# A change to a kernel

A Trainium2 kernel in raw Bass. Each change is traced through the code before it is run; then its result is given, and at the end why.

## The inputs

The reference program's inputs, by name, type and shape:

~~~text
x: float32 [2, 512, 1024]
ctx_4096: float32 [2, 1024, 1024]
L0_attn_attn_qkvw: float32 [1024, 3072]
L0_attn_attn_qkvb: float32 [3072]
L0_attn_attn_ow: float32 [1024, 1024]
L0_attn_attn_ob: float32 [1024]
L0_xattn_x1_scale: float32 [1]
L0_xattn_x1_zp: float32 [1]
L0_xattn_x2_scale: float32 [1]
L0_xattn_x2_zp: float32 [1]
L0_ffn_W_base: float32 [1024, 1024]
L0_ffn_b_base: float32 [1024]
L0_ffn_W_router: float32 [8, 1024]
L0_ffn_A: float32 [8, 16, 1024]
L0_ffn_B: float32 [8, 1024, 16]
~~~

## The kernel

This version passes the check below. Parts that the changes do not touch are left out, as marked.

~~~python
import concourse.bass as bass
from concourse import mybir
from concourse.alu_op_type import AluOpType as ALU
from contextlib import ExitStack
def decoder_layer(nc, xT, x, wqkv, qkvb, ow, ob, ctx_in, scales, wbT, bb, art, bt, out):
    f32, f32r, bf16, u32 = mybir.dt.float32, mybir.dt.float32r, mybir.dt.bfloat16, mybir.dt.uint32
    ACT = mybir.ActivationFunctionType
    AX = mybir.AxisListType.X
    P = 128
    H = x.shape[1]
    TOK = x.shape[0]
    NB = ctx_in.shape[0]
    S = TOK // NB
    KT = H // P
    HD = 32
    HPG = P // HD
    G = H // P
    QT = S // P
    NS = HPG * QT
    UNITS = G * NB
    SM_SCALE = float(HD) ** -0.5
    NE = 8
    ER = art.shape[2] - NE
    R = ER // NE
    SCALING = 32.0 / R
    EPS = 1e-5
    QMAX = 255.0
    MAGIC = 1.5 * 2.0 ** 23
    PACK_HI2, PACK_LO, SHIFT = HD, 2 * HD, 3 * HD
    NT = TOK // P
    PACK_INC = 6 * 16
    es = ExitStack()
    with es:
        KB = 1024
        base = 16512
        def at(name, off, shape, dt):
            return nc.alloc_sbuf_tensor_at(name, shape, dt, offset=base + int(off * KB))
# ... lines 38 to 40 left out
        w_hi = at("w_hi", 64, [P, 3, KT, P], f32r)
        w_lo = at("w_lo", 76, [P, 3, KT, P], f32r)
        w_raw = at("w_raw", 88, [P, 3, KT, P], f32)
        q_hi = at("q_hi", 100, [P, S], f32r)
        q_lo = at("q_lo", 102, [P, S], f32r)
        k_hi = at("k_hi", 104, [P, S], f32r)
        k_lo = at("k_lo", 106, [P, S], f32r)
        qp = at("qp", 108, [P, 2, HPG, S], f32r)
        kp = at("kp", 124, [P, 2, HPG, S], f32r)
# ... lines 50 to 62 stand in the diff
        c_q = at("c_q", 204, [P, H], bf16)
        m_col = at("m_col", 206, [P, NS], f32)
        sc = at("sc", 206.0625, [P, 12], f32)
        consts = at("consts", 206.125, [P, 4], f32)
# ... lines 67 to 71 left out
        rt = at("rt", 206.59375, [P, 40], f32)
# ... lines 73 to 94 left out
        bt_raw = at("bt_raw", 100, [P, H], f32)
        xb = at("xb", 180, [P, 2, H], f32)
# ... lines 97 to 121 stand in the diff
        wq_in = [es.enter_context(nc.semaphore(f"wq_in{half}")) for half in range(2)]
        w_first = [es.enter_context(nc.semaphore(f"w_first{n}")) for n in (1, 2)]
        by_parity = {n: [es.enter_context(nc.semaphore(f"{n}_{q}")) for q in range(2)]
                     for n in ("a_in", "xr_in", "x2_in", "x2_out", "o_out")}
        packed = [es.enter_context(nc.semaphore(f"packed{j}")) for j in range(HPG)]
# ... lines 127 to 137 left out
        def stages(s):
            if not isinstance(s, int):
                return True, True, True
# ... lines 141 to 146 stand in the diff
        def bank(i, lo=0, hi=512):
            return banks[i][:, lo:hi]
        @block.sync
        def _(sp):
# ... lines 151 to 153 left out
            for half in range(2):
                ks = slice(half * KT // 2, (half + 1) * KT // 2)
                sp.dma_start(w_raw[:, 0, ks], wqkv[0, :, 0, ks]).then_inc(wq_in[half], 16)
                if half == 0:
# ... lines 158 to 164 stand in the diff
                sp.dma_start(sc[:, n:n + 1], scales[n].rearrange("(a n) -> a n", a=1).to_broadcast([P, 1])).then_inc(sem["const_in"], 16)
            for k in range(KT):
                load_x(1, k)
            sp.dma_start(ob_sb[:, :], ob.rearrange("(a n) -> a n", a=1).to_broadcast([P, H])).then_inc(sem["const_w"], 16)
# ... lines 169 to 175 left out
                    sp.wait_ge(sem["st_mm"], NS * (s - 2) + QT * (j + 1))
                for dst, row, src in parts:
                    sp.dma_start(dst[row:row + HD, par, j, :].bitcast(f32), src[rows, :].bitcast(f32)).then_inc(packed[j], 16)
            def load_ow(h, projected):
                sp.wait_ge(sem["proj_done"], projected)
                for k in range(KT):
                    sp.dma_start(big_raw[:, k, h * S:(h + 1) * S], ow[k * P:(k + 1) * P, h * S:(h + 1) * S]).then_inc(big_in[h][k], 16)
            def load_c2(b):
                sp.wait_ge(sem["c2_out"], 16 * KT * (b + 1))
                sp.dma_start(c2[:, b], c2_d[b * KT:(b + 1) * KT].rearrange("k p n -> p k n")).then_inc(c2_in[b], 16)
# ... lines 186 to 191 stand in the diff
                    if not isinstance(s, int) or s >= 1:
                        wait_alone(sp, sem["ctxq_ok"], s)
                    sp.dma_start(c_raw[:, :], ctx_tiles[bass.ds(s, 1)].rearrange("a p n -> (a p) n")).then_inc(sem["ctxq_in"], 16)
                if proj and par == 0 and (not isinstance(s, int) or s < UNITS - 2):
                    if isinstance(s, int) and s == 0:
                        sp.wait_ge(sem["wq_lo"], 2)
                    wait_alone(sp, sem["w_split"], 3 * (g + 1) - 1)
                    sp.dma_start(w_raw[:].rearrange("p a k c -> p (a k c)"), wq_v[bass.ds(g + 1, 1)].rearrange("a p n -> (a p) n")).then_inc(sem["w_in"], 16)
                if isinstance(s, int) and s == UNITS - 1:
# ... lines 201 to 211 stand in the diff
                    if 2 not in early:
                        pack(s, par, 2, "q")
                if maxima:
                    sp.wait_ge(sem["m_ok"], s)
                    for half in range(2):
                        sp.dma_start(qp[SHIFT + half:SHIFT + half + 1, 1 - par, :, :].rearrange("a j (t q) -> a (j t) q", q=P).bitcast(f32),
                                     m_row[:, half, :].bitcast(f32)).then_inc(sem["shift_in"], 16)
                if isinstance(s, int) and s == UNITS - 1:
                    sp.wait_ge(sem["proj_done"], 3 * UNITS)
# ... lines 221 to 253 left out
                sp.wait_ge(sem["ctx_ok"], UNITS - 1 + q)
                sp.dma_start(cx_raw[:, q, KT - 1, :], ctxs[:, 0:P]).then_inc(sem["cx7_in"], 16)
            for j in range(HPG):
                sp.wait_ge(packed[j], PACK_INC * UNITS)
            sp.wait_ge(sem["ctx_out"], 16 * (UNITS - 3))
            load_first_tile(0)
            load_c2(1)
# ... lines 261 to 270 stand in the diff
            load_residual(1, 1, 0)
# ... lines 272 to 294 left out
                    sp.wait_ge(sem["xb_ok"], n - 1)
# ... lines 296 to 310 left out
                wait_alone(sp, sem["o_ok"], n + 1)
# ... lines 312 to 334 left out
        def _(pe):
            def split_mm(dst, lhs, rhs, k, last_k, first=None):
                for n, (a, b) in enumerate(((0, 0), (0, 1), (1, 0))):
# ... lines 338 to 353 stand in the diff
                cols = slice(par * S, (par + 1) * S)
# ... lines 355 to 360 stand in the diff
                        mm = nc.tensor.transpose(bank(PROJ0, t * P, (t + 1) * P), vT[:, t * P:(t + 1) * P], ident[:, :])
                    mm.then_inc(sem["vt_mm"], 1)
                def project(n):
                    piece, k = n // KT, n % KT
                    dst = bank(PROJ1 if piece != 1 else PROJ0)
                    if first and piece == 0 and k in (0, KT // 2):
                        pe.wait_ge(sem["wq_lo"], 1 + 2 * k // KT)
                    elif k == 0:
                        pe.wait_ge(sem["w_split"], 3 * g + piece)
                        if piece == 0 and not first:
                            pe.wait_ge(sem["vT_ok"], s)
                        if piece == 1 and not first:
                            pe.wait_ge(sem["v_ok"], s)
                        if piece == 2:
                            pe.wait_ge(sem["lo_ok"], 2 * s + 1)
                    if isinstance(s, int) and s < NB and piece == 0:
                        pe.wait_ge(sem["x_lo_ok"], s * KT + k + 1)
                    mm = split_mm(dst, (w_hi[:, piece, k, :], w_lo[:, piece, k, :]),
                                  (big_hi[:, k, cols], big_lo[:, k, cols]), k, KT - 1)
                    if k == KT - 1:
                        mm.then_inc(sem["proj_done"], 1)
                def score(n):
# ... lines 383 to 409 stand in the diff
                        pe.wait_ge(sem["ctx_ok"], s - 2)
                    for t in range(QT):
                        pe.wait_ge(sem["exp_ok"], NS * (s - 1) - QT + t + 1)
                        for j in range(HPG):
                            mm = nc.tensor.matmul(banks[context_bank(s - 2)][j * HD:(j + 1) * HD, :], v_nat[:, par, t, j * HD:(j + 1) * HD],
                                                  probs[:, j, t, :], start=(t == 0), stop=(t == QT - 1), skip_group_check=True)
                    mm.then_inc(sem["pv_mm"], 1)
                def last_steps():
                    sums = 0
# ... lines 419 to 430 stand in the diff
                                    pe.wait_ge(c2_in[sums // (2 * KT)], 16)
                                if sums == 2 * KT:
                                    pe.wait_ge(sem["ctx_ok"], UNITS - 1)
                                column_sums(sums // (2 * KT), sums % (2 * KT))
                                sums += 1
                    if maxima:
# ... lines 437 to 440 left out
                if not proj:
                    last_steps()
                    return
                done = 0
# ... lines 445 to 459 stand in the diff
                h, k = n // KT, n % KT
                mm = nc.tensor.matmul(bank(2 - 2 * b + h), onesb[:, :], c2[:, b, k, h * 512:(h + 1) * 512],
# ... lines 462 to 468 stand in the diff
                    pe.wait_ge(sem["cx_lo_ok"], n + 1)
# ... lines 470 to 473 left out
                elif not isinstance(n, int) or n >= 1:
                    pe.wait_ge(sem["r1_ok"], n)
                for k in range(KT):
                    if isinstance(n, int) and n < 2 and h == 0 and k == KT - 1:
# ... lines 478 to 485 stand in the diff
                                  (big_hi[:, k, h * 512:(h + 1) * 512], big_lo[:, k, h * 512:(h + 1) * 512]), k, KT - 1)
                mm.then_inc(sem["a_mm" if h else "a_half"], 1)
            def transpose_c1(m):
# ... lines 489 to 492 left out
                for k in range(KT):
                    mm = nc.tensor.transpose(c1p[:, k * P:(k + 1) * P], c1[:, k * P:(k + 1) * P], identb[:, :])
# ... lines 495 to 531 left out
                    pe.wait_ge(sem["hw_ok"], n)
# ... lines 533 to 539 left out
                        pe.wait_ge(sem["r3_ok"], n - 1)
# ... lines 541 to 552 left out
                pe.wait_ge(sem["hw_ok"], n + 1)
                if not isinstance(n, int) or n >= 1:
                    pe.wait_ge(sem["hwtlo_ok"], n)
# ... lines 556 to 559 left out
                nc.tensor.transpose(banks[5][:, 0:P], hw[:, :], ident[:, :]).then_inc(sem["hwt_mm"], 1)
            def experts(n, par, halves=(0, 1)):
                pe.wait_ge(sem["hwtlo_ok"], n + 1)
# ... lines 563 to 567 left out
                mm.then_inc(sem["c_mm" if h else "c_half"], 1)
# ... lines 569 to 589 left out
        def _(act):
            def split_x(b, ks):
                cols = slice(b * S, (b + 1) * S)
                for k in ks:
# ... lines 594 to 600 stand in the diff
                nc.scalar.activation(big_hi[:, k, cols], big_raw[:, k, cols], ACT.Identity).then_inc(sem["ow_hi"], 1)
# ... lines 602 to 631 stand in the diff
                    if prev:
                        wait_alone(act, sem["vt_mm"], s)
                    nc.scalar.activation(vT[:, :], bank(PROJ1), ACT.Identity,
                                         bias=bias[:, bass.ds(g, 1), 2:3].rearrange("p a b -> p (a b)")).then_inc(sem["vT_ok"], 1)
# ... lines 636 to 646 left out
                act.wait_ge(sem["st_mm"], NS * (UNITS - 1 + q))
# ... lines 648 to 739 left out
                act.wait_ge(sem["nm3"], n + 1)
                if not more:
                    nc.scalar.activation(r3[:, par, 0:512], r3[:, par, 0:512], ACT.Identity, scale=mv[:, 0, 2:3], bias=mv[:, 0, 3:4]).then_inc(sem["o_first"], 1)
                    return
                nc.scalar.activation(r3[:, par, :], r3[:, par, :], ACT.Identity, scale=mv[:, 0, 2:3], bias=mv[:, 0, 3:4]).then_inc(sem["o_ok"], 1)
# ... lines 745 to 752 left out
        def _(pool):
            def split_w(g_next, piece, done):
                if done is None:
                    pool.wait_ge(w_first[piece - 1], 16)
                else:
# ... lines 758 to 792 stand in the diff
                if proj:
                    wait_alone(pool, sem["ctxq_in"], 16 * (s + 1))
# ... lines 795 to 809 stand in the diff
            def residual(par, i):
                pool.wait_ge(by_parity["xr_in"][par], 16 * (i + 1))
                nc.gpsimd.tensor_tensor(xres[:, par, :], xres[:, par, :], ob_sb[:, :], ALU.add).then_inc(sem["xr_ok"], 1)
# ... lines 813 to 857 left out
                    pool.wait_ge(sem["r3_ok"], n - 1)
                nc.gpsimd.tensor_tensor(xb[:, par, :], x2s[:, par, :], bb_sb[:, :], ALU.add).then_inc(sem["xb_ok"], 1)
# ... lines 860 to 868 left out
        @block.vector
# ... lines 870 to 877 stand in the diff
                    if b == 0 and k in (0, 2):
                        split_wq(k // 2)
# ... lines 880 to 914 stand in the diff
                def low(piece):
                    dve.wait_ge(sem["hi_ok"], 2 * s + piece + 1)
                    hi, lo = ((q_hi, q_lo), (k_hi, k_lo))[piece]
                    nc.vector.scalar_tensor_tensor(lo[:, :], bank(PROJ1 if piece == 0 else PROJ0),
                                                   bias[:, bass.ds(g, 1), piece:piece + 1].rearrange("p a b -> p (a b)"),
                                                   hi[:, :].bitcast(f32), ALU.add, ALU.subtract).then_inc(sem["lo_ok"], 1)
# ... lines 921 to 925 left out
                def round_context():
                    dve.wait_ge(sem["ctxq_2"], s + 1)
                    nc.vector.tensor_scalar(c_q[:, :], c_raw[:, :], MAGIC, consts[:, 2:3], ALU.add, ALU.subtract).then_inc(sem["ctxq_ok"], 1)
                if maxima:
                    dve.wait_ge(sem["vt_mm"], s)
# ... lines 931 to 956 stand in the diff
                        dve.wait_ge(sem["shift_in"], 32 * (s - 1))
# ... lines 958 to 965 stand in the diff
            step(3, 1, 1)
# ... lines 967 to 972 left out
            def column_correction(b):
                dve.wait_ge(sem["cs_mm"], b + 1)
                for h in range(2):
                    last = nc.vector.tensor_scalar(corr[:, b, h * 512:(h + 1) * 512], bank(2 - 2 * b + h), sc[:, 9:10], sc[:, 5:6], ALU.mult, ALU.mult)
# ... lines 977 to 980 left out
            def split_last_group(q):
                dve.wait_ge(sem["cx7_hi"], q + 1)
                nc.vector.tensor_tensor(cx_lo[q][:, KT - 1, :], cx_raw[:, q, KT - 1, :], cx_hi[q][:, KT - 1, :].bitcast(f32), ALU.subtract).then_inc(sem["cx7_lo"], 1)
# ... lines 984 to 990 stand in the diff
            split_last_group(0)
# ... lines 992 to 1031 left out
                    dve.wait_ge(sem["c_mm"], n - 1)
# ... lines 1033 to 1035 left out
            def route(n):
# ... lines 1037 to 1040 left out
                nc.vector.max_index(ridx[:, :], rt[:, 0:8], logits).then_inc(sem["rv2"], 1)
                nc.vector.tensor_scalar(rt[:, 16:17], rt[:, 0:1], -1.0, None, ALU.mult).then_inc(sem["rv3"], 1)
# ... lines 1043 to 1060 stand in the diff
                    dve.wait_ge(sem["hwt_mm"], n)
                nc.vector.tensor_tensor(hw[:, :].rearrange("p (e r) -> p e r", r=R), banks[4][:, 0:ER].rearrange("p (e r) -> p e r", r=R),
                                        rt[:, 24:32].unsqueeze(2).to_broadcast([P, NE, R]), ALU.mult).then_inc(sem["hw_ok"], 1)
            def split_hw(n):
                dve.wait_ge(sem["hwt_mm"], n + 1)
                if not isinstance(n, int) or n >= 1:
                    dve.wait_ge(sem["c_mm"], n)
                nc.vector.tensor_copy(hwT_hi[:, :], banks[5][:, 0:P]).then_inc(sem["hwthi_ok"], 1)
                dve.wait_ge(sem["hwthi_ok"], n + 1)
                nc.vector.tensor_tensor(hwT_lo[:, :], banks[5][:, 0:P], hwT_hi[:, :].bitcast(f32), ALU.subtract).then_inc(sem["hwtlo_ok"], 1)
# ... lines 1071 to 1113 left out
            nc.vector.tensor_scalar(sc[:, 11:12], sc[:, 9:10], sc[:, 10:11], float(H), ALU.mult, ALU.mult).then_inc(sem["sc_ok"], 1)
            dve.wait_ge(sem["sc_ok"], 5)
# ... lines 1116 to 1137 left out
                    dve.wait_ge(sem["c_mm"], n + 1)
                dve.wait_ge(sem["xb_ok"], n + 1)
# ... lines 1140 to 1145 left out
                    last.then_inc(sem["r3_ok"], 1)
                    dve.wait_ge(sem["r3_ok"], n + 1)
                if not isinstance(n, int) or n >= 1:
                    dve.wait_ge(sem["o_ok"], n)
# ... lines 1150 to 1155 left out
                    dve.wait_ge(sem["c_mm" if h else "c_half"], n + 1 if h else 1)
                    nc.vector.tensor_tensor(r3[:, par, cols], bank(2 * par + h), xb[:, par, cols], ALU.add).then_inc(sem["r3_ok" if h else "r3_half"], 1)
                    dve.wait_ge(sem["r3_ok" if h else "r3_half"], n + 1 if h else 1)
                    last = nc.vector.bn_stats(st[:, 0, h, :], r3[:, par, cols])
                last.then_inc(sem["st3"], 1)
                aggregate(0, n + 1, "st3", "mv3", "ve3")
                minus_mean(0, n + 1, "rstd3", "nm3")
                dve.wait_ge(sem["nm3"], n + 1)
                nc.vector.tensor_scalar(r3[:, par, 512:1024], r3[:, par, 512:1024], mv[:, 0, 2:3], mv[:, 0, 3:4], ALU.mult, ALU.add).then_inc(sem["o_second"], 1)
# ... lines 1165 to 1175 left out
def kernel(x, ctx_4096, L0_attn_attn_qkvw, L0_attn_attn_qkvb, L0_attn_attn_ow, L0_attn_attn_ob,
# ... lines 1177 to 1181 left out
    P = 128
    B, S, H = x.shape
# ... lines 1184 to 1198 left out
    E, R, _ = L0_ffn_A.shape
# ... lines 1200 to 1208 left out
~~~

## The check

Each version is built for the chip and then run in the instruction-level simulator with its race detector on. The run must end, and the outputs must be finite and agree with the reference within bounds. A version can fail by a data race, a semaphore race, a deadlock, NaN or inf, wrong values, a read of memory that it has not written, or a refusal by the build. The simulator fills memory that was never written with NaN and refuses most reads of bytes that still belong to an earlier tile. The race detector takes semaphore waits and drains, with what follows from them, as order. Queue order serves between TensorE's matmuls and transposes, except in the row-tile case below; on another engine it does not order a compute instruction's write after an earlier compute instruction's read, whatever the distance. It also counts as data races, when nothing orders them, two engines on one PSUM bank and 32-partition quadrant, reads included; two matmuls from different row tiles of one tiling mode into one bank and quadrant; and two Pool instructions in which different Q7 cores both read or both write the same 16 partitions, the cores being counted from each operand's start partition. A wait on an engine's compute instruction covers its earlier compute instructions. Most reads of SBUF or PSUM bytes last written under another tensor's name are refused, padding included.

## Change 1, to the kernel above

~~~diff
--- before.py
+++ after.py
@@ -50,13 +50,14 @@
         probs = at("probs", 140, [P, HPG, QT, S], f32)
         v_nat = at("v_nat", 172, [P, 2, QT, P], f32)
         vT = at("vT", 176, [P, S], f32)
-        psumk = at("psumk", 178, [P, HPG, S], f32)
-        recip = at("recip", 186, [P, S], f32)
+        l_col = at("l_col", 178, [P, 2, NS], f32)
+        r_col = at("r_col", 178.125, [P, NS], f32)
+        r_row = at("r_row", 178.25, [NS, P], f32)
+        r_all = at("r_all", 186, [P, S], f32)
         ctxs = at("ctxs", 188, [P, S], f32)
         ident = at("ident", 190, [P, P], f32)
         identb = at("identb", 190.5, [P, P], bf16)
         m_row = at("m_row", 190.75, [NS, 2, P], f32r)
-        ones = at("ones", 191.75, [P, HD], f32)
         bias = at("bias", 191.875, [P, G, 3], f32)
         c_raw = at("c_raw", 192, [P, H], f32)
         ob_sb = at("ob_sb", 200, [P, H], f32)
@@ -97,25 +98,32 @@
         x2s = at("x2s", 192, [P, 2, H], f32)
         bb_sb = at("bb_sb", 200, [P, H], f32)
         banks = [es.enter_context(nc.psum_tensor(f"bank{i}", [P, 512], f32)) for i in range(8)]
-        PROJ0, PROJ1, MAX0, ST0, CTX, LSUM = 0, 1, 2, 4, 6, 7
+        PROJ0, PROJ1, ST0, CTX = 0, 1, 4, 6
+        MAX = (2, 3, 7)
         def rows_bank(s):
-            return PROJ1 if isinstance(s, int) and s == UNITS else LSUM
+            return PROJ1 if isinstance(s, int) and s == UNITS else PROJ0
+        def recip_bank(s):
+            if isinstance(s, int) and s >= UNITS:
+                return PROJ1 if s == UNITS else MAX[2]
+            return CTX
         def context_bank(u):
             return PROJ0 if isinstance(u, int) and u == UNITS - 2 else CTX
         ctx_d = nc.dram_tensor("ctx_scratch", [H, TOK], f32).ap()
         c2_d = nc.dram_tensor("c2_scratch", [NB * KT, P, H], bf16).ap()
         x2_d = nc.dram_tensor("x2_scratch", [TOK, H], f32).ap()
+        r_d = nc.dram_tensor("r_scratch", [NS, P], f32).ap()
+        r_heads = r_d.rearrange("(j t) q -> j (t q)", t=QT)
         ctx_v = ctx_d.rearrange("(k p) t -> p k t", p=P)
         ctx_tiles = ctx_in.rearrange("b (k p) n -> (b k) p n", p=P)
-        names = """x_hi_ok x_lo_ok wq_hi wq_lo const_in w_in w_hi_ok w_split proj_done hi_ok lo_ok vT_ok vt_mm v_ok
-        max_mm rowmax m_mm m_hi_ok m_ok shift_in st_mm exp_ok pool_sum psum_ok pv_mm l_mm recip_ok ctx_ok
+        names = """x_hi_ok x_lo_ok wq_hi wq_lo bias_in const_in w_in w_hi_ok w_split proj_done hi_ok lo_ok vT_ok vt_mm v_ok
+        max_mm rowmax m_mm m_hi_ok m_ok shift_in st_mm exp_ok sum_ok pv_mm r_ok r_mm r_row_ok r_out r_in ctx_ok
         ctx_out const_ok idb_ok ctxq_in ctxq_1 ctxq_2 ctxq_ok c2_out ow_hi ow_lo wb_in const_w
         cs_mm corr_ok sc_ok
         cx_hi_ok cx_lo_ok cx7_in cx7_hi cx7_lo xr_ok a_half a_mm r1_half r1_ok st1 mv1 ve1 rstd1 nm1 x1_ok qp1 qp2 c1_ok tr_mm c1T_ok
         rs_mm b_mm k1 kc_ok x1c_ok t_ok r2_ok st2 mv2 ve2 rstd2 nm2 x2_ok
         bt_in bt_hi_ok bt_ok art_in wb_hi wb_lo_even wb_lo_odd xt_mm xt_ok xthi_ok xtlo_ok h_mm rv1 rv2 rv3 re_ok
-        rw1 rw2 rw3 rw4 rw5 comb_ok hw_ok hwt_mm hwthi_ok hwtlo_ok c_mm c_half xb_ok r3_ok st3 mv3 ve3 rstd3 nm3
-        o_ok o_first o_second r3_half passed minus_ok""".split()
+        rw1 weights comb_ok hw_ok hwt_mm hwthi_ok hwtlo_ok c_mm c_half xb_ok r3_ok st3 mv3 ve3 rstd3 nm3
+        o_ok o_first o_second r3_half passed plus_ok scale_q w_scaled""".split()
         sem = {n: es.enter_context(nc.semaphore(n)) for n in names}
         big_in = [[es.enter_context(nc.semaphore(f"big_in{b}_{k}")) for k in range(KT)] for b in range(NB)]
         c2_in = [es.enter_context(nc.semaphore(f"c2_in{b}")) for b in range(NB)]
@@ -141,6 +149,8 @@
             return s < UNITS, 1 <= s <= UNITS, s >= 2
         def divides(s):
             return not isinstance(s, int) or s >= 3
+        def score_slot(n):
+            return 2 + (38 * n + 14) // 15
         def wait_alone(eng, semaphore, value):
             eng.wait_ge(semaphore, value)
             eng.sem_inc(sem["passed"], 1)
@@ -158,7 +168,7 @@
                     load_x(0, 0)
             for k in range(1, KT):
                 load_x(0, k)
-            sp.dma_start(bias[:, :, :], qkvb).then_inc(sem["const_in"], 16)
+            sp.dma_start(bias[:, :, :], qkvb).then_inc(sem["bias_in"], 16)
             for n in (1, 2):
                 sp.dma_start(w_raw[:, n], wqkv[0, :, n]).then_inc(w_first[n - 1], 16)
             for n in range(4):
@@ -186,6 +196,17 @@
             def store_context(u, q, gu):
                 wait_alone(sp, sem["ctx_ok"], u + 1)
                 sp.dma_start(ctx_d[bass.ds(gu * P, P), q * S:(q + 1) * S], ctxs[:, :]).then_inc(sem["ctx_out"], 16)
+            def store_recip(u):
+                sp.wait_ge(sem["r_row_ok"], u + 1)
+                if not isinstance(u, int) or u >= 1:
+                    sp.wait_ge(sem["r_in"], 16 * HPG * u)
+                sp.dma_start(r_d, r_row[:, :]).then_inc(sem["r_out"], 16)
+            def spread_recip(u):
+                sp.wait_ge(sem["r_out"], 16 * (u + 1))
+                if not isinstance(u, int) or u >= 1:
+                    sp.wait_ge(sem["ctx_ok"], u)
+                for j in range(HPG):
+                    sp.dma_start(r_all[j * HD:(j + 1) * HD, :], r_heads[j:j + 1, :].to_broadcast([HD, S])).then_inc(sem["r_in"], 16)
             def step(s, par, g):
                 proj, maxima, finish = stages(s)
                 if proj:
@@ -201,11 +222,16 @@
                     load_ow(0, 3 * s)
                 if divides(s) and (not isinstance(s, int) or s < UNITS):
                     store_context(s - 3, 1 - par, g - 2 + par)
+                if finish:
+                    store_recip(s - 2)
                 if proj:
                     sp.wait_ge(sem["lo_ok"], 2 * s + 1)
                     early = range(HPG if isinstance(s, int) and s < 2 else 2)
                     for j in early:
                         pack(s, par, j, "q")
+                if finish:
+                    spread_recip(s - 2)
+                if proj:
                     sp.wait_ge(sem["lo_ok"], 2 * s + 2)
                     pack(s, par, 0, "k")
                     pack(s, par, 1, "k")
@@ -261,10 +287,11 @@
             store_context(UNITS - 3, 1, G - 2)
             load_last_group(0)
             store_context(UNITS - 2, 0, G - 1)
+            store_recip(UNITS - 1)
+            spread_recip(UNITS - 1)
             load_ow(1, 3 * UNITS)
             sp.wait_ge(sem["ctx_out"], 16 * (UNITS - 2))
             load_first_tile(1)
-            sp.wait_ge(sem["l_mm"], UNITS)
             load_residual(0, 0, 0)
             load_last_group(1)
             store_context(UNITS - 1, 1, G - 1)
@@ -338,16 +365,6 @@
                     mm = nc.tensor.matmul(dst, lhs[a], rhs[b], start=(k == 0 and n == 0) if first is None else False,
                                           stop=(k == last_k and n == 2))
                 return mm
-            def row_sums(u):
-                pe.wait_ge(sem["psum_ok"], HPG * (u + 1))
-                if not isinstance(u, int) or u + 2 <= UNITS:
-                    pe.wait_ge(sem["m_ok"], u + 2)
-                if isinstance(u, int) and u >= UNITS - 2:
-                    pe.wait_ge(sem["recip_ok"], u)
-                for j in range(HPG):
-                    mm = nc.tensor.matmul(banks[LSUM][j * HD:(j + 1) * HD, :], ones[:, :], psumk[:, j, :],
-                                          start=True, stop=True, skip_group_check=True)
-                mm.then_inc(sem["l_mm"], 1)
             def step(s, par, g):
                 proj, maxima, finish = stages(s)
                 first = isinstance(s, int) and s == 0
@@ -355,6 +372,8 @@
                 def transpose_v():
                     pe.wait_ge(sem["vT_ok"], s)
                     pe.wait_ge(sem["lo_ok"], 2 * s)
+                    if not isinstance(s, int) or s >= 2:
+                        pe.wait_ge(sem["m_ok"], s - 1)
                     if isinstance(s, int) and s == 1:
                         pe.wait_ge(sem["const_ok"], 1)
                     for t in range(QT):
@@ -383,27 +402,35 @@
                     j, t = n // QT, n % QT
                     if t == 0:
                         pe.wait_ge(packed[j], PACK_INC * s)
-                    if n >= 2:
-                        pe.wait_ge(sem["rowmax"], NS * (s - 1) + n - 1)
-                    nc.tensor.matmul(bank(MAX0 + n % 2), qp[0:SHIFT, 1 - par, j, t * P:(t + 1) * P],
+                    if n >= 3:
+                        pe.wait_ge(sem["sum_ok"], NS * (s - 1) + n - 2)
+                    elif n == 0 and (not isinstance(s, int) or s >= 2):
+                        pe.wait_ge(sem["sum_ok"], NS * (s - 1))
+                    nc.tensor.matmul(bank(MAX[n % 3]), qp[0:SHIFT, 1 - par, j, t * P:(t + 1) * P],
                                      kp[0:SHIFT, 1 - par, j, :], start=True, stop=True).then_inc(sem["max_mm"], 1)
                 def maxima_to_rows():
                     pe.wait_ge(sem["rowmax"], NS * s)
-                    if not isinstance(s, int) or 3 <= s < UNITS:
-                        pe.wait_ge(sem["recip_ok"], s - 2)
+                    if proj:
+                        pe.wait_ge(sem["lo_ok"], 2 * s + 2)
                     nc.tensor.transpose(banks[rows_bank(s)][0:NS, 0:P], m_col[:, :], ident[:, :]).then_inc(sem["m_mm"], 1)
+                def recip_to_rows():
+                    pe.wait_ge(sem["r_ok"], s - 1)
+                    if divides(s):
+                        pe.wait_ge(sem["ctx_ok"], s - 2)
+                    nc.tensor.transpose(banks[recip_bank(s)][0:NS, P:2 * P], r_col[:, :], ident[:, :]).then_inc(sem["r_mm"], 1)
                 def score_t(n):
                     j, t = n // QT, n % QT
                     if n == 0:
                         pe.wait_ge(sem["shift_in"], 32 * (s - 1))
                         if isinstance(s, int) and s == 2:
-                            pe.wait_ge(sem["minus_ok"], 1)
+                            pe.wait_ge(sem["plus_ok"], 1)
                     if n >= 2:
                         pe.wait_ge(sem["exp_ok"], NS * (s - 2) + n - 1)
                     nc.tensor.matmul(bank(ST0 + n % 2), kp[0:SHIFT + 2, par, j, t * P:(t + 1) * P],
                                      qp[0:SHIFT + 2, par, j, :], start=True, stop=True).then_inc(sem["st_mm"], 1)
                 def context():
                     pe.wait_ge(sem["v_ok"], s - 1)
+                    pe.wait_ge(sem["r_row_ok"], s - 1)
                     if isinstance(s, int) and s == UNITS:
                         pe.wait_ge(sem["v_ok"], s)
                     elif divides(s):
@@ -419,12 +446,10 @@
                     for n in range(NS):
                         if maxima:
                             score(n)
-                            if n == 1:
-                                row_sums(s - 3)
+                        if n == 2:
+                            recip_to_rows()
                         score_t(n)
                         if not maxima:
-                            if n == 4:
-                                row_sums(s - 3)
                             until = (n + 1) * 8 // 5 if n < 10 else 2 * KT + (n - 9) * 2 * KT // 6
                             while sums < until:
                                 if sums % (2 * KT) == 0:
@@ -445,15 +470,15 @@
                 for q in range(3 * NS):
                     if proj and q % 2 == 0:
                         project(q // 2)
-                    if maxima and done < NS and 15 * (q - FIRST_SCORE) >= 32 * done:
+                    if maxima and done < NS and q == score_slot(done):
                         score(done)
                         done += 1
                     if maxima and q == 3 * NS - 3:
                         maxima_to_rows()
                     if finish and q % 3 == 2:
                         score_t(q // 3)
-                    if divides(s) and q == 4:
-                        row_sums(s - 3)
+                    if finish and q == 6:
+                        recip_to_rows()
                 if finish:
                     context()
             def column_sums(b, n):
@@ -462,7 +487,6 @@
                                       start=(k == 0), stop=(k == KT - 1))
                 if n == 2 * KT - 1:
                     mm.then_inc(sem["cs_mm"], 1)
-            FIRST_SCORE = 11
             steps_of(pe, step)
             def out_project(n, par, h):
                 if h == 0:
@@ -478,8 +502,6 @@
                         pe.wait_ge(sem["cx7_lo"], n + 1)
                     if isinstance(n, int) and n == 0:
                         pe.wait_ge(sem["ow_lo"], h * KT + k + 1)
-                    if isinstance(n, int) and n == 0 and h == 0 and k == 5:
-                        row_sums(UNITS - 1)
                     if h and k == KT // 2 and (not isinstance(n, int) or n >= 1):
                         transpose_c1(n - 1)
                     mm = split_mm(bank(h), (cx_hi[par][:, k, :], cx_lo[par][:, k, :]),
@@ -594,7 +616,7 @@
                     act.wait_ge(big_in[b][k], 16)
                     nc.scalar.activation(big_hi[:, k, cols], big_raw[:, k, cols], ACT.Identity).then_inc(sem["x_hi_ok"], 1)
             split_x(0, range(KT))
-            act.wait_ge(sem["const_in"], 16 * 5)
+            act.wait_ge(sem["scale_q"], 1)
             def round_ow(h, k):
                 cols = slice(h * S, (h + 1) * S)
                 act.wait_ge(big_in[h][k], 32)
@@ -602,30 +624,39 @@
             def step(s, par, g):
                 proj, maxima, finish = stages(s)
                 prev = not isinstance(s, int) or s >= 1
-                for i in range(NS):
+                def exp_scores(i):
                     j, t = i // QT, i % QT
-                    if finish:
-                        act.wait_ge(sem["st_mm"], NS * (s - 2) + i + 1)
-                        if t == 0 and (not isinstance(s, int) or s >= 3):
-                            if j == 0:
-                                act.wait_ge(sem["pv_mm"], s - 2)
-                            act.wait_ge(sem["psum_ok"], HPG * (s - 3) + j + 1)
-                        nc.scalar.activation(probs[:, j, t, :], bank(ST0 + i % 2), ACT.Exp, scale=SM_SCALE).then_inc(sem["exp_ok"], 1)
-                    if proj and i in (4, 10):
-                        piece = 0 if i == 4 else 1
-                        wait_alone(act, sem["proj_done"], 3 * s + piece + 1)
-                        if prev:
-                            for h in range(HPG):
-                                wait_alone(act, packed[h], PACK_INC * s)
-                        nc.scalar.activation((q_hi, k_hi)[piece][:, :], bank(PROJ1 if piece == 0 else PROJ0), ACT.Identity,
-                                             bias=bias[:, bass.ds(g, 1), piece:piece + 1].rearrange("p a b -> p (a b)")).then_inc(sem["hi_ok"], 1)
-                    if isinstance(s, int) and s == 0 and i in (4, 10):
-                        split_x(1, range(5) if i == 4 else range(5, KT))
-                    if isinstance(s, int) and s == UNITS - 1 and i >= NS - KT:
-                        round_ow(0, i - (NS - KT))
-                    if isinstance(s, int) and s == UNITS + 1 and i == 6:
+                    act.wait_ge(sem["st_mm"], NS * (s - 2) + i + 1)
+                    if i == 0 and (not isinstance(s, int) or s >= 3):
+                        act.wait_ge(sem["pv_mm"], s - 2)
+                    nc.scalar.activation(probs[:, j, t, :], bank(ST0 + i % 2), ACT.Exp).then_inc(sem["exp_ok"], 1)
+                def exp_sum(n):
+                    act.wait_ge(sem["rowmax"], NS * (s - 1) + n + 1)
+                    nc.scalar.activation(bank(MAX[n % 3]), bank(MAX[n % 3]), ACT.Exp, bias=m_col[:, n:n + 1],
+                                         accum_out=l_col[:, 1 - par, n:n + 1]).then_inc(sem["sum_ok"], 1)
+                def round_piece(piece):
+                    wait_alone(act, sem["proj_done"], 3 * s + piece + 1)
+                    if prev:
+                        for h in range(HPG):
+                            wait_alone(act, packed[h], PACK_INC * s)
+                    nc.scalar.activation((q_hi, k_hi)[piece][:, :], bank(PROJ1 if piece == 0 else PROJ0), ACT.Identity,
+                                         bias=bias[:, bass.ds(g, 1), piece:piece + 1].rearrange("p a b -> p (a b)")).then_inc(sem["hi_ok"], 1)
+                done = 0
+                for q in range(3, 3 * NS + 3):
+                    if finish and q % 3 == 0:
+                        exp_scores(q // 3 - 1)
+                    if maxima and done < NS and q == (score_slot(done) + 3 if proj else 3 * done + 3):
+                        exp_sum(done)
+                        done += 1
+                    if proj and q in (16, 33):
+                        round_piece(0 if q == 16 else 1)
+                    if isinstance(s, int) and s == 0 and q in (16, 33):
+                        split_x(1, range(5) if q == 16 else range(5, KT))
+                    if isinstance(s, int) and s == UNITS - 1 and q % 3 == 0 and q // 3 > NS - KT:
+                        round_ow(0, q // 3 - 1 - (NS - KT))
+                    if isinstance(s, int) and s == UNITS + 1 and q == 21:
                         split_first_tile(0)
-                    if isinstance(s, int) and s == UNITS + 1 and i == 12:
+                    if isinstance(s, int) and s == UNITS + 1 and q == 39:
                         split_last_group(0)
                 if proj:
                     act.wait_ge(sem["proj_done"], 3 * s + 3)
@@ -758,35 +789,23 @@
                     pool.wait_ge(sem["w_in"], 16 * g_next)
                 if done is not None:
                     wait_alone(pool, sem["proj_done"], done)
+                if piece == 0:
+                    nc.gpsimd.tensor_scalar(w_raw[:, 0], w_raw[:, 0], SM_SCALE, 0.0, ALU.mult, ALU.add).then_inc(sem["w_scaled"], 1)
+                    pool.wait_ge(sem["w_scaled"], g_next)
                 nc.gpsimd.tensor_scalar(w_hi[:, piece], w_raw[:, piece], 1.0, 0.0, ALU.mult, ALU.add).then_inc(sem["w_hi_ok"], 1)
                 pool.wait_ge(sem["w_hi_ok"], 3 * g_next + piece)
                 nc.gpsimd.tensor_tensor(w_lo[:, piece], w_raw[:, piece], w_hi[:, piece].bitcast(f32), ALU.subtract).then_inc(sem["w_split"], 1)
-            for half in range(2):
-                ks = slice(half * KT // 2, (half + 1) * KT // 2)
-                pool.wait_ge(wq_in[half], 16)
-                nc.gpsimd.tensor_scalar(w_hi[:, 0, ks], w_raw[:, 0, ks], 1.0, 0.0, ALU.mult, ALU.add).then_inc(sem["wq_hi"], 1)
             nc.gpsimd.memset(ident[:, :], 0.0).then_inc(sem["idb_ok"], 1)
-            nc.gpsimd.memset(ones[:, :], 1.0).then_inc(sem["idb_ok"], 1)
             nc.gpsimd.memset(onesb[:, :], 1.0).then_inc(sem["idb_ok"], 1)
             nc.gpsimd.memset(consts[:, 0:1], -0.5).then_inc(sem["idb_ok"], 1)
             nc.gpsimd.iota(iota[:, :], [[1, NE]], channel_multiplier=0, allow_small_or_imprecise_dtypes=True).then_inc(sem["idb_ok"], 1)
-            pool.wait_ge(sem["idb_ok"], 5)
+            pool.wait_ge(sem["idb_ok"], 4)
             nc.gpsimd.affine_select(out=ident[:, :], in_=ident[:, :], compare_op=ALU.not_equal, fill=1.0,
                                     base=0, pattern=[[-1, P]], channel_multiplier=1).then_inc(sem["idb_ok"], 1)
-            pool.wait_ge(sem["idb_ok"], 6)
+            pool.wait_ge(sem["idb_ok"], 5)
             nc.gpsimd.tensor_copy(identb[:, :], ident[:, :]).then_inc(sem["const_ok"], 1)
             split_w(0, 1, None)
             split_w(0, 2, None)
-            def add_keys(s, j):
-                u = s - 2
-                pool.wait_ge(sem["exp_ok"], NS * u + QT * (j + 1))
-                if j == 0 and (not isinstance(s, int) or s >= 3):
-                    pool.wait_ge(sem["l_mm"], s - 2)
-                nc.gpsimd.tensor_tensor(psumk[:, j, :], probs[:, j, 0, :], probs[:, j, 1, :], ALU.add).then_inc(sem["pool_sum"], 1)
-                pool.wait_ge(sem["pool_sum"], 2 * HPG * u + 2 * j + 1)
-                nc.gpsimd.tensor_tensor(psumk[:, j, :], psumk[:, j, :], probs[:, j, 2, :], ALU.add).then_inc(sem["pool_sum"], 1)
-                pool.wait_ge(sem["pool_sum"], 2 * HPG * u + 2 * j + 2)
-                nc.gpsimd.tensor_tensor(psumk[:, j, :], psumk[:, j, :], probs[:, j, 3, :], ALU.add).then_inc(sem["psum_ok"], 1)
             def step(s, par, g):
                 proj, maxima, finish = stages(s)
                 split = proj and par == 1 and (not isinstance(s, int) or s < UNITS - 1)
@@ -795,15 +814,8 @@
                     if isinstance(s, int) and s == 0:
                         pool.wait_ge(sem["sc_ok"], 3)
                     nc.gpsimd.tensor_scalar(c_raw[:, :], c_raw[:, :], sc[:, 6:7], sc[:, 3:4], ALU.mult, ALU.add).then_inc(sem["ctxq_1"], 1)
-                if finish:
-                    add_keys(s, 0)
                 if split:
                     split_w(g + 1, 0, 3 * s + 1)
-                if finish:
-                    add_keys(s, 1)
-                    add_keys(s, 2)
-                    add_keys(s, 3)
-                if split:
                     split_w(g + 1, 1, 3 * s + 2)
                     split_w(g + 1, 2, 3 * s + 3)
             steps_of(pool, step)
@@ -870,8 +882,11 @@
         def _(dve):
             def split_wq(half):
                 ks = slice(half * KT // 2, (half + 1) * KT // 2)
+                dve.wait_ge(wq_in[half], 16)
+                nc.vector.tensor_scalar(w_hi[:, 0, ks], w_raw[:, 0, ks], SM_SCALE, None, ALU.mult).then_inc(sem["wq_hi"], 1)
                 dve.wait_ge(sem["wq_hi"], half + 1)
-                nc.vector.tensor_tensor(w_lo[:, 0, ks], w_raw[:, 0, ks], w_hi[:, 0, ks].bitcast(f32), ALU.subtract).then_inc(sem["wq_lo"], 1)
+                nc.vector.scalar_tensor_tensor(w_lo[:, 0, ks], w_raw[:, 0, ks], SM_SCALE, w_hi[:, 0, ks].bitcast(f32),
+                                               ALU.mult, ALU.subtract).then_inc(sem["wq_lo"], 1)
             def split_x(b, ks):
                 cols = slice(b * S, (b + 1) * S)
                 for k in ks:
@@ -880,35 +895,45 @@
                     dve.wait_ge(sem["x_hi_ok"], b * KT + k + 1)
                     nc.vector.tensor_tensor(big_lo[:, k, cols], big_raw[:, k, cols], big_hi[:, k, cols].bitcast(f32), ALU.subtract).then_inc(sem["x_lo_ok"], 1)
             split_x(0, range(KT))
-            dve.wait_ge(sem["const_in"], 16 * 5)
-            nc.vector.reciprocal(sc[:, 4:5], sc[:, 0:1])
-            nc.vector.reciprocal(sc[:, 6:7], sc[:, 2:3])
-            nc.vector.tensor_scalar(sc[:, 5:6], sc[:, 0:1], sc[:, 2:3], None, ALU.mult)
-            nc.vector.tensor_scalar(sc[:, 7:8], sc[:, 1:2], 0.0, QMAX, ALU.max, ALU.min)
-            nc.vector.tensor_scalar(sc[:, 8:9], sc[:, 3:4], 0.0, QMAX, ALU.max, ALU.min).then_inc(sem["sc_ok"], 1)
-            dve.wait_ge(sem["sc_ok"], 1)
-            nc.vector.tensor_scalar(sc[:, 7:9], sc[:, 7:9], MAGIC, -MAGIC, ALU.add, ALU.add).then_inc(sem["sc_ok"], 1)
-            dve.wait_ge(sem["sc_ok"], 2)
-            nc.vector.tensor_tensor(sc[:, 9:10], sc[:, 7:8], sc[:, 1:2], ALU.subtract)
-            nc.vector.tensor_tensor(sc[:, 10:11], sc[:, 8:9], sc[:, 3:4], ALU.subtract).then_inc(sem["sc_ok"], 1)
-            dve.wait_ge(sem["sc_ok"], 3)
-            for n in range(2):
-                last = nc.vector.tensor_scalar(consts[:, 1 + n:2 + n], sc[:, 7 + n:8 + n], MAGIC, None, ALU.add)
-            last.then_inc(sem["sc_ok"], 1)
-            dve.wait_ge(sem["sc_ok"], 4)
+            dve.wait_ge(sem["bias_in"], 16)
+            nc.vector.tensor_scalar(bias[:, :, 0], bias[:, :, 0], SM_SCALE, None, ALU.mult).then_inc(sem["scale_q"], 1)
+            def quant_constants():
+                dve.wait_ge(sem["const_in"], 16 * 4)
+                nc.vector.reciprocal(sc[:, 4:5], sc[:, 0:1])
+                nc.vector.reciprocal(sc[:, 6:7], sc[:, 2:3])
+                nc.vector.tensor_scalar(sc[:, 5:6], sc[:, 0:1], sc[:, 2:3], None, ALU.mult)
+                nc.vector.tensor_scalar(sc[:, 7:8], sc[:, 1:2], 0.0, QMAX, ALU.max, ALU.min)
+                nc.vector.tensor_scalar(sc[:, 8:9], sc[:, 3:4], 0.0, QMAX, ALU.max, ALU.min).then_inc(sem["sc_ok"], 1)
+                dve.wait_ge(sem["sc_ok"], 1)
+                nc.vector.tensor_scalar(sc[:, 7:9], sc[:, 7:9], MAGIC, -MAGIC, ALU.add, ALU.add).then_inc(sem["sc_ok"], 1)
+                dve.wait_ge(sem["sc_ok"], 2)
+                nc.vector.tensor_tensor(sc[:, 9:10], sc[:, 7:8], sc[:, 1:2], ALU.subtract)
+                nc.vector.tensor_tensor(sc[:, 10:11], sc[:, 8:9], sc[:, 3:4], ALU.subtract).then_inc(sem["sc_ok"], 1)
+                dve.wait_ge(sem["sc_ok"], 3)
+                for n in range(2):
+                    last = nc.vector.tensor_scalar(consts[:, 1 + n:2 + n], sc[:, 7 + n:8 + n], MAGIC, None, ALU.add)
+                last.then_inc(sem["sc_ok"], 1)
+                dve.wait_ge(sem["sc_ok"], 4)
             def split_ow(h, k):
                 cols = slice(h * S, (h + 1) * S)
                 dve.wait_ge(sem["ow_hi"], h * KT + k + 1)
                 nc.vector.tensor_tensor(big_lo[:, k, cols], big_raw[:, k, cols], big_hi[:, k, cols].bitcast(f32), ALU.subtract).then_inc(sem["ow_lo"], 1)
             def divide(u):
-                if not isinstance(u, int) or u >= 1:
-                    dve.wait_ge(sem["ctx_ok"], u)
-                dve.wait_ge(sem["l_mm"], u + 1)
-                nc.vector.reciprocal(recip[:, :], bank(LSUM)).then_inc(sem["recip_ok"], 1)
-                dve.wait_ge(sem["recip_ok"], u + 1)
+                dve.wait_ge(sem["r_in"], 16 * HPG * (u + 1))
+                dve.wait_ge(sem["pv_mm"], u + 1)
                 if not isinstance(u, int) or u >= 1:
                     dve.wait_ge(sem["ctx_out"], 16 * u)
-                nc.vector.tensor_tensor(ctxs[:, :], bank(context_bank(u)), recip[:, :], ALU.mult).then_inc(sem["ctx_ok"], 1)
+                nc.vector.tensor_tensor(ctxs[:, :], bank(context_bank(u)), r_all[:, :], ALU.mult).then_inc(sem["ctx_ok"], 1)
+            def invert_sums(u, q):
+                dve.wait_ge(sem["sum_ok"], NS * (u + 1))
+                if not isinstance(u, int) or u >= 1:
+                    dve.wait_ge(sem["r_mm"], u)
+                nc.vector.reciprocal(r_col[:, :], l_col[:, q]).then_inc(sem["r_ok"], 1)
+            def copy_recip(u):
+                dve.wait_ge(sem["r_mm"], u + 1)
+                if not isinstance(u, int) or u >= 1:
+                    dve.wait_ge(sem["r_out"], 16 * u)
+                nc.vector.tensor_copy(r_row[:, :], banks[recip_bank(u + 2)][0:NS, P:2 * P]).then_inc(sem["r_row_ok"], 1)
             def step(s, par, g):
                 proj, maxima, finish = stages(s)
                 begin = isinstance(s, int) and s == 0
@@ -931,26 +956,31 @@
                     if not isinstance(s, int) or s >= 3:
                         dve.wait_ge(sem["pv_mm"], s - 2)
                     nc.vector.tensor_copy(v_nat[:, 1 - par].rearrange("p t c -> p (t c)"), bank(PROJ0)).then_inc(sem["v_ok"], 1)
-                if divides(s) and proj:
+                if divides(s):
                     divide(s - 3)
+                if finish:
+                    invert_sums(s - 2, par)
                 for n in range(NS):
                     if maxima:
                         dve.wait_ge(sem["max_mm"], NS * (s - 1) + n + 1)
                         if n == 0 and (not isinstance(s, int) or s >= 2):
                             dve.wait_ge(sem["m_mm"], s - 1)
-                        nc.vector.reduce_max(m_col[:, n:n + 1], bank(MAX0 + n % 2), AX).then_inc(sem["rowmax"], 1)
-                    if proj and n in (3, 10):
-                        low(0 if n == 3 else 1)
+                        nc.vector.reduce_max(m_col[:, n:n + 1], bank(MAX[n % 3]), AX, negate=True).then_inc(sem["rowmax"], 1)
+                    if finish and n == 2:
+                        copy_recip(s - 2)
+                    if proj and n in (5, 11):
+                        low(0 if n == 5 else 1)
                     if proj and n == 8 and not begin:
                         clip_context()
-                    if begin and n in (3, 10):
-                        split_x(1, range(4) if n == 3 else range(4, KT))
-                    if proj and n == 12 and not begin:
+                    if begin and n in (5, 11):
+                        split_x(1, range(4) if n == 5 else range(4, KT))
+                    if proj and n == 13 and not begin:
                         round_context()
                 if begin:
+                    quant_constants()
                     clip_context()
                     round_context()
-                    nc.vector.memset(kp[SHIFT:SHIFT + 2, :, :, :].bitcast(f32), -1.0).then_inc(sem["minus_ok"], 1)
+                    nc.vector.memset(kp[SHIFT:SHIFT + 2, :, :, :].bitcast(f32), 1.0).then_inc(sem["plus_ok"], 1)
                 if maxima:
                     dve.wait_ge(sem["m_mm"], s)
                     if not isinstance(s, int) or s >= 2:
@@ -958,8 +988,6 @@
                     nc.vector.tensor_copy(m_row[:, 0, :], banks[rows_bank(s)][0:NS, 0:P]).then_inc(sem["m_hi_ok"], 1)
                     dve.wait_ge(sem["m_hi_ok"], s)
                     nc.vector.tensor_tensor(m_row[:, 1, :], banks[rows_bank(s)][0:NS, 0:P], m_row[:, 0, :].bitcast(f32), ALU.subtract).then_inc(sem["m_ok"], 1)
-                if not proj:
-                    divide(s - 3)
             step(0, 0, 0)
             step(1, 1, 0)
             step(2, 0, 1)
@@ -984,7 +1012,9 @@
             for k in range(2):
                 split_ow(0, k)
             divide(UNITS - 2)
+            invert_sums(UNITS - 1, 1)
             column_correction(0)
+            copy_recip(UNITS - 1)
             for k in range(2, KT):
                 split_ow(0, k)
             split_first_tile(0)
@@ -1043,18 +1073,18 @@
                 dve.wait_ge(sem["rv2"], n + 1)
                 nc.vector.tensor_copy(rt[:, 21:23], ridx[:, 0:2]).then_inc(sem["rw1"], 1)
                 dve.wait_ge(sem["re_ok"], n + 1)
-                nc.vector.tensor_tensor(rt[:, 17:18], rt[:, 8:9], rt[:, 9:10], ALU.add).then_inc(sem["rw2"], 1)
-                dve.wait_ge(sem["rw2"], n + 1)
-                nc.vector.reciprocal(rt[:, 18:19], rt[:, 17:18]).then_inc(sem["rw3"], 1)
-                dve.wait_ge(sem["rw3"], n + 1)
-                nc.vector.tensor_scalar(rt[:, 19:21], rt[:, 8:10], rt[:, 18:19], SCALING, ALU.mult, ALU.mult).then_inc(sem["rw4"], 1)
-                dve.wait_ge(sem["rw4"], n + 1)
+                nc.vector.tensor_tensor(rt[:, 17:18], rt[:, 8:9], rt[:, 9:10], ALU.add).then_inc(sem["weights"], 1)
+                dve.wait_ge(sem["weights"], 4 * n + 1)
+                nc.vector.reciprocal(rt[:, 18:19], rt[:, 17:18]).then_inc(sem["weights"], 1)
+                dve.wait_ge(sem["weights"], 4 * n + 2)
+                nc.vector.tensor_scalar(rt[:, 19:21], rt[:, 8:10], rt[:, 18:19], SCALING, ALU.mult, ALU.mult).then_inc(sem["weights"], 1)
+                dve.wait_ge(sem["weights"], 4 * n + 3)
                 dve.wait_ge(sem["rw1"], n + 1)
                 for e in range(2):
                     last = nc.vector.tensor_scalar(rt[:, 24 + 8 * e:32 + 8 * e], iota[:, :], rt[:, 21 + e:22 + e], rt[:, 19 + e:20 + e],
                                                    ALU.is_equal, ALU.mult)
-                last.then_inc(sem["rw5"], 1)
-                dve.wait_ge(sem["rw5"], n + 1)
+                last.then_inc(sem["weights"], 1)
+                dve.wait_ge(sem["weights"], 4 * n + 4)
                 nc.vector.tensor_tensor(rt[:, 24:32], rt[:, 24:32], rt[:, 32:40], ALU.add).then_inc(sem["comb_ok"], 1)
                 dve.wait_ge(sem["comb_ok"], n + 1)
                 if not isinstance(n, int) or n >= 1:
~~~

### Trace

1. Hunks in order.
- SBUF: `psumk`, `recip`, `ones` go. `l_col`, `r_col`, `r_row` lie at 178 KB and `r_all` at 186.
- Banks: MAX = 2, 3, 7. Row maxima go to PROJ0 (PROJ1 at s=UNITS). Reciprocal rows go to CTX, then PROJ1, then bank 7. DRAM `r_scratch` and new semaphores appear.
- SP: `bias_in`, `store_recip`, `spread_recip`; the `l_mm` wait before `load_residual` goes.
- PE: `row_sums` goes, `score` waits on `sum_ok`, `recip_to_rows` is added, slots change.
- ACT: `exp_sum` works in place on a MAX bank with `accum_out`.
- Pool: key sums go, `w_scaled` is added.
- DVE: scaled wq and bias, `quant_constants`, `invert_sums`, `copy_recip`, negated maxima, kp rows +1.0.
- Routing: `weights` replaces rw2 to rw5.

2. Space. `l_col` is 2*16*4 = 128 B, ending at 178.125. `r_col` is 64 B, ending at 178.1875. `r_row` runs from 178.25 to 178.75. `r_all` is 2 KB, 186 to 188. None of these meet.

3. Weights and bias. Is Pool's in-place scaling ordered before the split? It waits `w_scaled >= g_next`, one increment per group from g=1, so the count matches. `w_hi_ok` starts with pieces 1 and 2 of group 0 (counts 1, 2), then piece 0 of group 1 waits 3, which is its own. The bias is scaled on DVE. ACT waits `scale_q`, and DVE's `low` waits `hi_ok` from ACT, so the same-engine read is ordered too. For the later constants, Pool's `sc_ok` 3 in step 0 is met by DVE after its step-0 loop, and `clip_context` follows, so no cycle forms.

4. Sizes: UNITS=16, NS=16, QT=HPG=4, taking S=512 and H=1024, which the bank and column widths fit. `score_slot` gives 2,5,8,10,13,15,18,20,23,25,28,30,33,35,38,40. All are distinct and below 45, where `maxima_to_rows` stands.

5. Middle step, deadlock? PE finishes piece 0 at q=14. ACT at q=16 does `exp_sum(4)`, then `round_piece(0)`; DVE has done rowmax 4 before `low(0)` at n=5. PE score 5 at q=15 needs exp_sum 2 only. Piece 1 ends at q=30; ACT at q=33 does `exp_sum(11)`, then rounds; DVE does rowmax 11 before `low(1)`. PE score 13 needs exp_sum 10. Piece 2 at q=32 waits `lo_ok` 2s+1. The loop advances.

6. MAX banks inside a step. For n=3, `sum_ok >= NS*(s-1)+1` is exp_sum 0, the former user of the same bank. For n=0 at s>=2, `sum_ok >= NS*(s-1)` covers all of the previous step, so n=1 and n=2 are covered as well. The same wait protects `m_col`: DVE overwrites column 0 only after `max_mm` of that score, which comes after ACT's last bias read. The in-place write is fp32 in PSUM, which the Trainium skill's PSUM page allows for ScalarE.

7. `l_col`. Step s writes half 1-par; step s+1 reads it as `par`. Step s+2 rewrites it after rowmax, which follows `invert_sums` on DVE. The tail's `invert_sums(15, 1)` reads what step 16 (par 0) wrote. Sound.

8. Reciprocal path. r_col's rewrite waits `r_mm >= u`, r_row's waits `r_out >= 16u`, r_d's waits `r_in >= 64u`, and r_all's waits `ctx_ok >= u`. The `(j t) q -> j (t q)` view gives four rows of 512, matching the column order j*QT+t. In CTX, `recip_to_rows` waits `ctx_ok >= s-2`, and `context` waits `r_row_ok >= s-1` before overwriting. At s=16 the PROJ1 copy is read on DVE at n=2, before rowmax 256, which `maxima_to_rows` waits for. These close.

9. PROJ0. The row transpose waits `lo_ok` 2s+2, and the next `transpose_v` waits `m_ok >= s-1`. At s=16 PROJ0 takes context 14 after `v_ok` 16. Closed.

10. Tail deadlock? DVE does `divide(14)` (r_in 960 from SP step 16), `invert_sums(15)`, then `column_correction(0)` waiting for cs_mm 1. PE passes n=2 on r_ok 16 and ctx_ok 15 and goes on to the sums, so `copy_recip(15)` is reached before PE's final `context` needs r_row_ok 16. It advances. The removed `l_mm` wait before `load_residual` also has cover for the small buffers: `spread_recip(15)` makes SP wait for r_out 256.

11. Other users of banks 2 and 3. `column_sums(b, n)` writes `bank(2 - 2 * b + h)`: for b=0, banks 2 and 3. In `last_steps` at s=17, n=0 gives `until = 8//5 = 1`, so `column_sums(0, 0)` writes bank 2 right after `score_t(0)`; n=1 gives 3, two more. `recip_to_rows`, the call that waits for `r_ok` 16 and through it `sum_ok` 256, comes only at n=2. Who used bank 2 last? In step 16 `exp_sum(15)` uses MAX[15 % 3] = MAX[0] = 2: ACT reads and writes all of it.

12. Is that ACT instruction ordered before PE's write? On PE in step 16, `score(15)` waits sum_ok 240+14 = 254, i.e. exp_sum 13. `maxima_to_rows` waits rowmax 256, which is exactly what releases exp_sum 15 and not its end. `context` waits at most exp_ok 240. On ACT at q=48, `exp_scores(15)` (exp_ok 240) is issued first and `exp_sum(15)` (q == 3*15+3) second, so 240 does not cover it.

13. PE in step 17: `score_t(0)` waits shift_in 512, which comes from SP after m_ok 16, from DVE after m_mm 16, from PE. DVE in step 16 waited only sum_ok 240; its sum_ok 256 wait stands in the tail after `divide(14)`. ACT is not in this chain. exp_ok 241, which would cover exp_sum 15, is first waited at n=2.

14. The remaining wait is `c2_in[0]`. The place of `load_c2(0)` is left out, as are four lines after `if maxima:`. Those lines are untouched and so cannot themselves name the new `sum_ok` or `r_ok`, though a helper they call may wait on them. `load_c2` itself waits only on `c2_out` of tiles quantised by step 7. SP's visible waits up to there (m_ok, r_row_ok, proj_done, ctx_ok) do not follow exp_sum 15 either. Before the change only DVE read banks 2 and 3 ahead of the column sums, and rowmax 256 closed that; the new ACT user reopens it.

15. Routing: the four `weights` increments per n are waited as 4n+1 to 4n+4, each after its own increment. Fine.

16. Weighing: values, space and progress hold. The one fault is the missing order between ACT's `exp_sum(15)` of step 16 on bank 2 and PE's first `column_sums` of step 17 on the same bank and quadrants. In time ACT probably finishes first, because shift_in goes through a DMA, but no printed semaphore says so and the detector counts only order. A data race is forecast; the hidden place of `load_c2(0)` is the residual doubt.

Verdict before the run: it fails with a data race (chance of passing: 23 in 100).

### Result

The version failed with a data race.

~~~text
PsumBankConflict: PSUM bank conflict (core 0): PE WRITE(bank2) and the earlier Activation WRITE(bank2) both use PSUM bank 2, partitions 0-31, and nothing orders them: the earlier instruction is Activation instruction #568 and engine PE is only synchronized with Activation instructions through #567.
Prior Instruction I-4341 : ACT Activation wait:S[rowmax]>=256 out=[dt.float32@bank2_set:[[512, 128], [1, 512]], dt.float32@l_col_64_set+31:[[32, 128], [1, 1]]] in=[dt.float32@bank2_set:[[512, 128], [1, 512]], dt.float32@m_col_76_set+15:[[16, 128], [1, 1]], 1, 0] func=ActivationFunctionType.Exp  update:S[sum_ok]++1
Current Instruction I-2468 :  PE Matmult wait:S[c2_in0]>=16 out=[dt.float32@bank2_set:[[512, 128], [1, 512]]] in=[dt.bfloat16@c2_86_set:[[16384, 128], [1, 512]], dt.bfloat16@onesb_79_set:[[128, 128], [1, 128]]] start_tensor_calc=True stop_tensor_calc=False tile_size=(128, 128) tile_position=(0, 0) 
~~~

## Trying a fix

Steps 11 to 14 found this: Activation #568 is `exp_sum(15)`, the PE write is `column_sums(0, 0)`, and only #567 is covered. PE needs `sum_ok` 256 before its sums. The removed `l_mm` wait also ordered `load_residual(0, 0, 0)` after `context`, likely needed; `pv_mm` restores that.

~~~diff
--- before.py
+++ after.py
@@ -293,4 +293,5 @@
             sp.wait_ge(sem["ctx_out"], 16 * (UNITS - 2))
             load_first_tile(1)
+            sp.wait_ge(sem["pv_mm"], UNITS)
             load_residual(0, 0, 0)
             load_last_group(1)
@@ -455,4 +456,6 @@
                                 if sums % (2 * KT) == 0:
                                     pe.wait_ge(c2_in[sums // (2 * KT)], 16)
+                                if sums == 0:
+                                    pe.wait_ge(sem["sum_ok"], NS * UNITS)
                                 if sums == 2 * KT:
                                     pe.wait_ge(sem["ctx_ok"], UNITS - 1)
~~~

`sum_ok` ends at 256, so the new PE wait covers `exp_sum(13)` and `exp_sum(15)` on banks 3 and 2. ACT reaches them after scores that PE issued in step 16, so no cycle forms. `pv_mm` ends at 16; the last `context` needs only loads that SP issues earlier. The remaining doubt is a buffer overlap or bank user in left-out tail lines that lost its order with `row_sums`. Chance of passing: 84 in 100.

The patched version passed the check.

The patched version passed, in the simulator only. The `sum_ok` wait orders bank 2's last exponential before the sums and so cures the race. The `pv_mm` wait was never run alone and is not proven. Its "likely needed" is a guess at left-out buffer addresses and may be more order than needed. It keeps the first residual load from overlapping the last `context`. The printed code shows no other place to mend.

## Why change 1 failed

The deciding rule is that two engines on one PSUM bank and quadrant need order, whether they read or write. It is in the check, and the Trainium skill's PSUM page reports `PSUM_COLLISION` on overlap. In the kernel before the change only DVE's maxima read banks 2 and 3 ahead of the column sums, and the `rowmax` wait in `maxima_to_rows` covered them.

On a chip (not run) the missing order is real. The DMA behind `shift_in` probably delays PE long enough, so actual harm is unclear.

The trace in hindsight. The forecast was right, and by the real cause. Steps 11 to 13 decided it.

Step 12 is false in "240+14 = 254, i.e. exp_sum 13": the line gives `NS * (s - 1) + n - 2` = 240+13 = 253, which is exp_sum 12. The conclusion is unaffected.

Step 14 rested on left-out lines, the place of `load_c2(0)`. That `load_c2` waits only on tiles "quantised by step 7" is backed by `ctx_tiles[bass.ds(s, 1)]` and `round_context`, but the lines that raise `c2_out` are not printed. The message settles the doubt: the matmul carries the `c2_in0` wait, yet PE is still not synchronized with the last exponential.

Step 10's cover for the removed `l_mm` wait named no buffer addresses. The patched version puts a `pv_mm` wait in that place, and its pass does not show whether one was needed.

To carry over. When a PSUM bank gains a user on another engine, find the first instruction of another engine that reads or writes that bank afterwards, and check that its waits, with what follows from them, cover the new user's last instruction, not merely the event that releases it.
